# A change to a kernel

A Trainium2 kernel in raw Bass. Each change is traced through the code before it is run; then its result is given, and at the end why.

## The inputs

From the reference program:

~~~python
kernel_name = 'mk_cond_seq_d4_seqx_r2_7553a3'
~~~

The reference program's inputs, by name, type and shape:

~~~text
x: float32 [8, 512, 512]
cond_256: float32 [8, 128]
L0_cond_norm_w: float32 [512, 128]
L0_cond_up_w: float32 [4096, 512]
L0_cond_down_w: float32 [512, 2048]
L1_cond_Wd: float32 [128, 512]
L1_cond_bd: float32 [128]
L1_cond_Wu: float32 [512, 128]
L1_cond_bu: float32 [512]
L1_cond_Wdd: float32 [65536, 128]
L1_cond_bdd: float32 [65536]
L1_cond_Wdu: float32 [65536, 128]
L1_cond_bdu: float32 [65536]
L2_cond_weight: float32 [512]
L2_cond_bias: float32 [512]
L2_cond_lin_w: float32 [512, 128]
L2_cond_lin_b: float32 [512]
L3_cond_attn_gamma_w: float32 [512, 128]
L3_cond_attn_beta_w: float32 [512, 128]
L3_cond_W_q: float32 [512, 512]
L3_cond_W_k: float32 [512, 512]
L3_cond_W_v: float32 [512, 512]
L3_cond_W_o: float32 [512, 512]
L3_cond_attn_alpha_w: float32 [512, 128]
L3_cond_ffn_gamma_w: float32 [512, 128]
L3_cond_ffn_beta_w: float32 [512, 128]
L3_cond_gate_w: float32 [2048, 512]
L3_cond_hidden_w: float32 [2048, 512]
L3_cond_out_w: float32 [512, 2048]
L3_cond_out_b: float32 [512]
L3_cond_ffn_alpha_w: float32 [512, 128]
~~~

## The kernel

This version passes the check below. Parts that the changes do not touch are left out, as marked.

~~~python
from contextlib import ExitStack
import concourse.bass as bass
from concourse import mybir
F32 = mybir.dt.float32
F16 = mybir.dt.float16
BF16 = mybir.dt.bfloat16
ALU = mybir.AluOpType
ACT = mybir.ActivationFunctionType
AX = mybir.AxisListType
P = 128
NB, S, D = 8, 512, 512
C = D // P
FF = 2048
NJ = FF // P
NH, DH = 16, 32
BN = 128
PIECE = 2048
UP_PIECES = 8
DOWN_PIECES = 4
RING = 4
# ... lines 21 to 28 stand in the diff
HY_PER_BATCH = HY_BLOCKS // NB
HY_CHUNKS = HY_PER_BATCH // HY_CHUNK
HY_USES = HY_CHUNKS // RING
HY_BANK = S // (2 * NB)
HY_HALF = HY_PER_BATCH // 2
assert HY_CHUNKS == NJ == UP_HALVES
# ... lines 35 to 39 left out
ROUND = 12582912.0
MAX_SCALE = 64.0
SCORE_SCALE = (NH / D) ** 0.5
G_SCALE = 16.0
assert G_SCALE == W_SCALE
FFN_RING = 2
# ... lines 46 to 49 left out
SQUARE_SLOTS = [7, 11]
SCALE_SLOTS = [10, 14]
HIGH_SLOT = 16
PREP_SLOTS = [0, 1, 2, 3, 4, 6, 9, 10, 13, 14]
# ... lines 54 to 59 stand in the diff
PV_LINB, PV_W, PV_B, PV_BU, PV_OUTB = range(5)
def layer0(nc, t, dram):
    with ExitStack() as ctx:
        def sb(name, shape, dt=F32):
            return ctx.enter_context(nc.sbuf_tensor(name, shape, dt))
        def sem(name):
            return ctx.enter_context(nc.semaphore(name))
        up_hi = sb("up_hi", [P, NJ, C, 2 * P], F16)
        up_lo = sb("up_lo", [P, NJ, C, 2 * P], F16)
        down_q = sb("down_q", [P, NJ, D], BF16)
        ring = sb("ring", [P, RING, HALF])
# ... lines 71 to 73 left out
        x_res = sb("x_res", [P, C, S])
# ... lines 75 to 86 left out
        hyw_hi = sb("hyw_hi", [P, 2, HALF], F16)
        hyw_lo = sb("hyw_lo", [P, 2, HALF], F16)
# ... lines 89 to 92 left out
        abs_sum = sb("abs_sum", [P, DOWN_HALVES])
        abs_tot = sb("abs_tot", [P, 1])
        w_mean = sb("w_mean", [P, 1])
        w_scale = sb("w_scale", [P, 1])
        w_mean127 = sb("w_mean127", [P, 1])
        ps_u = ctx.enter_context(nc.psum_tensor("ps_u", [P, 4, S], F32))
        ps_hy = ctx.enter_context(nc.psum_tensor("ps_hy", [P, 2, S], F32))
        ps_d = ctx.enter_context(nc.psum_tensor("ps_d", [P, S], F32))
# ... lines 101 to 105 left out
        ring_in = [sem(f"ring_in{s}") for s in range(RING)]
        piece_act = sem("piece_act")
        piece_dve = sem("piece_dve")
        consts_set = sem("consts_set")
        cond_split = sem("cond_split")
# ... lines 111 to 118 stand in the diff
        sumsq_ready = sem("sumsq_ready")
        sumsq_done = sem("sumsq_done")
        sqrt_done = sem("sqrt_done")
        rstd_ready = sem("rstd_ready")
# ... lines 123 to 138 left out
        y_ready = sem("y_ready")
        y_stored = sem("y_stored")
        hyw_hi_done = sem("hyw_hi_done")
        hyw_done = sem("hyw_done")
# ... lines 143 to 148 stand in the diff
            @block.sync
            def _(sp):
                sp.dma_start(condw, dram["cond_w"]).then_inc(condw_in, 16)
                sp.dma_start(cond[:], dram["cond"]).then_inc(condw_in, 16)
                sp.dma_start(x_next[:], dram["x"][0]).then_inc(x_next_in, 16)
# ... lines 154 to 170 stand in the diff
                    sp.dma_start(ring[:, k % RING, :],
                                 dram["hyper"][(HY_CHUNKS // 2) * p + k // 2, :, (k % 2) * HALF:(k % 2 + 1) * HALF])\
                        .then_inc(ring_in[k % RING], 16)
                def store_hyper(p, i):
                    sp.wait_ge(hy_copied, 4 * p + (2 * i + 2))
                    sp.dma_start(dram["hyper_out"][p, i], hy_out[:, i, :, :]).then_inc(hy_stored[i], 16)
                def store_y(p):
                    sp.wait_ge(y_ready, C * p + C)
                    sp.dma_start(dram["y"][p], x_res[:]).then_inc(y_stored, 16)
                def batch(b, last):
                    p = b - 1
                    if not (isinstance(b, int) and b == 1):
                        store_y(b - 2)
                        sp.wait_ge(y_stored, 16 * b + (-16))
                    sp.dma_start(x_res[:], dram["x"][p]).then_inc(x_res_in, 16)
                    if not last:
                        sp.wait_ge(h0_ready, C * b + C)
                        sp.dma_start(x_next[:], dram["x"][b + 1]).then_inc(x_next_in, 16)
                    for k in range(RING, HY_CHUNKS):
                        load_hyper(p, k)
                        if k == 13:
                            store_hyper(p, 0)
                    for k in range(RING):
# ... lines 194 to 200 stand in the diff
                batch(NB - 1, True)
                batch_tail = NB - 1
                store_y(NB - 2)
                sp.wait_ge(y_stored, 16 * (NB - 1))
                sp.dma_start(x_res[:], dram["x"][batch_tail]).then_inc(x_res_in, 16)
                for k in range(RING, HY_CHUNKS):
# ... lines 207 to 212 left out
                    sp.wait_ge(hy_stored[i], 16 * NB)
            @block.gpsimd
            def _(pool):
                nc.gpsimd.memset(t["ones"][:], 1.0).then_inc(consts_set, 1)
# ... lines 217 to 237 stand in the diff
                for i in range(8):
                    for c in range(C):
                        last = nc.tensor.matmul(ps_hy[:, 0, (C * i + c) * NB:(C * i + c + 1) * NB],
                                                condw[:, i, c * P:(c + 1) * P], cond[:], start=True, stop=True)
                last.then_inc(cond_done, 1)
                def sum_squares(n):
                    pe.wait_ge(sumsq_ready, n + 1)
                    nc.tensor.matmul(ps_sq[:], t["ones"][:], sumsq[:], start=True, stop=True)\
                        .then_inc(sumsq_done, 1)
                def hyper(p, k):
                    pe.wait_ge(hyw_done, HY_CHUNKS * p + (k + 1))
                    if k % 4 == 0 and not (isinstance(p, int) and p == 0 and k < 8):
                        pe.wait_ge(hy_copied, 4 * p + (k // 4 - 1))
                    for m in range(HY_CHUNK):
# ... lines 252 to 254 left out
                        nc.tensor.matmul(out, hyw_hi[:, k % 2, w], cond_hl[:], start=True, stop=False)
                        mm = nc.tensor.matmul(out, hyw_lo[:, k % 2, w], cond_h0[:], start=False, stop=True)
                    mm.then_inc(hy_mm, 1)
                def spread(p):
                    pe.wait_ge(max_col_ready, p + 1)
                    if not (isinstance(p, int) and p == 0):
                        pe.wait_ge(y_part, C * p)
                    for bank, col in ((ps_d, inv_col), (ps_sq, max_col)):
                        for k in range(4):
                            mm = nc.tensor.matmul(bank[:, k * P:(k + 1) * P],
                                                  col[:, k:k + 1].broadcast_to((P, P)), t["ident"][:],
                                                  start=True, stop=True)
# ... lines 267 to 272 stand in the diff
                    for j in range(NJ):
                        mm = nc.tensor.matmul(ps_d[:], down_q[:, j, c * P:(c + 1) * P], q[:, j, :],
                                              start=(j == 0), stop=(j == NJ - 1))
# ... lines 276 to 282 left out
                def batch(b, last):
                    first = isinstance(b, int) and b == 0
                    for j in range(NJ):
                        if first:
                            pe.wait_ge(piece_dve, j + 1)
                        if j >= 2:
                            pe.wait_ge(h_done, NJ * b + (j - 1))
                        elif not first:
# ... lines 291 to 302 left out
                        if not first:
                            if j == 0:
                                spread(b - 1)
                            else:
                                hyper(b - 1, j - 1)
                            if j in DOWN_SLOTS:
# ... lines 309 to 332 stand in the diff
                batch(NB - 1, True)
                spread(NB - 1)
                for k in range(HY_CHUNKS):
                    hyper(NB - 1, k)
                pe.wait_ge(h_done, NJ * NB)
                for j in range(NJ):
                    if j % 4 == 0:
                        pe.wait_ge(q_ready, 4 * (NB - 1) + j // 4 + 1)
                    for c in range(C):
                        mm = nc.tensor.matmul(ps_u[:, c, :], down_q[:, j, c * P:(c + 1) * P], q[:, j, :],
# ... lines 343 to 346 left out
            def _(act):
                def squares(n):
                    act.wait_ge(x_next_in, 16 * n + 16)
                    for c in range(C):
                        if c < 2:
                            if not (isinstance(n, int) and n == 0):
# ... lines 353 to 356 left out
                def high_parts(n):
                    if not (isinstance(n, int) and n == 0):
# ... lines 359 to 362 left out
                def root(n):
                    act.wait_ge(sumsq_done, n + 1)
                    if not (isinstance(n, int) and n == 0):
                        act.wait_ge(h0_ready, C * n)
                    nc.scalar.activation(rstd[:], ps_sq[:], ACT.Sqrt, bias=t["eps6"][:], scale=1.0 / D)\
                        .then_inc(sqrt_done, 1)
                def piece(n):
                    act.wait_ge(ring_in[n % RING], 16 * (n // RING + 1))
                    nc.scalar.activation(up_hi[:, n, :, :].rearrange("p c f -> p (c f)"),
                                         ring[:, n % RING, :], ACT.Copy, scale=UP_SCALE).then_inc(piece_act, 1)
                def hyper_high(p, k):
                    act.wait_ge(ring_in[k % RING], (16 * HY_USES) * p + 16 * (SETUP_USES + k // RING + 1))
                    if not (isinstance(p, int) and p == 0 and k < 2):
# ... lines 376 to 387 stand in the diff
                squares(0)
                act.wait_ge(cond_done, 1)
                nc.scalar.activation(t["cn"][:].rearrange("p i c b -> p (i c b)"), ps_hy[:, 0, 0:8 * C * NB],
# ... lines 391 to 393 left out
                for c in range(C):
                    nc.scalar.activation(t["tar"][:, c, :], t["cn"][:, CN_LIN, c, :], ACT.Tanh,
                                         bias=t["pvec"][:, PV_LINB, c:c + 1]).then_inc(cond_out, 1)
                root(0)
                piece(0)
                high_parts(0)
                for n in range(1, AHEAD):
                    piece(n)
                def batch(b, last):
                    first = isinstance(b, int) and b == 0
                    for j in range(NJ):
                        act.wait_ge(up_done, NJ * b + (j + 1))
                        if j >= 2:
                            act.wait_ge(h_done, NJ * b + (j - 1))
                        elif not first:
                            act.wait_ge(h_done, NJ * b)
                        nc.scalar.activation(gelu[:, j % 2, :], ps_u[:, 2 * (j % 2) + 1, :], ACT.Gelu,
                                             scale=1.0 / (UP_SCALE * ACT_SCALE)).then_inc(gelu_done, 1)
# ... lines 412 to 420 stand in the diff
                            hyper_high(b - 1, j)
                        if j == 11 and not last:
# ... lines 423 to 428 stand in the diff
                batch(1, False)
                with act.Fori(2, NB - 1) as b:
                    batch(b, False)
# ... lines 432 to 436 left out
            def _(dve):
                def add_squares(n):
                    dve.wait_ge(square_done, C * n + 2)
                    if not (isinstance(n, int) and n == 0):
                        dve.wait_ge(sumsq_done, n)
                    nc.vector.tensor_tensor(sumsq[:], tmp[:, 0, :], tmp[:, 1, :], ALU.add).then_inc(square_used, 2)
                    for c in range(2, C):
                        dve.wait_ge(square_done, C * n + (c + 1))
                        dve.wait_ge(square_used, C * n + c)
                        nc.vector.tensor_tensor(sumsq[:], sumsq[:], tmp[:, c % 2, :], ALU.add)\
                            .then_inc(square_used, 1)
                    dve.wait_ge(square_used, C * n + C)
                    dve.sem_inc(sumsq_ready, 1)
                def normalise(n):
                    dve.wait_ge(sqrt_done, n + 1)
                    nc.vector.reciprocal(rstd[:], rstd[:]).then_inc(rstd_ready, 1)
                    dve.wait_ge(rstd_ready, n + 1)
                    for c in range(C):
                        nc.vector.scalar_tensor_tensor(out=x_next[:, c, :], in0=x_next[:, c, :],
                                                       scalar=t["cn"][:, CN_NORM, c, bass.ds(n, 1)],
                                                       in1=rstd[:], op0=ALU.mult, op1=ALU.mult)\
# ... lines 458 to 463 left out
                def piece(n):
                    dve.wait_ge(piece_act, n + 1)
                    nc.vector.scalar_tensor_tensor(out=up_lo[:, n, :, :].rearrange("p c f -> p (c f)"),
# ... lines 467 to 477 stand in the diff
                                                   scalar=HW_SCALE, in1=hyw_hi[:, k % 2, :],
                                                   op0=ALU.mult, op1=ALU.subtract).then_inc(hyw_done, 1)
                def hyper_out(p, i):
                    dve.wait_ge(hy_mm, HY_CHUNKS * p + (4 * i + 4))
                    if not (isinstance(p, int) and p == 0):
                        dve.wait_ge(hy_stored[i // 2], 16 * p)
                    first = (i % 2) * HY_BANK
                    nc.vector.tensor_reduce(hy_out[:, i // 2, :, first:first + HY_BANK],
                                            ps_hy[:, i % 2, :].rearrange("p (m k b) -> p b m k", k=2, b=NB),
                                            AX.X, ALU.add).then_inc(hy_copied, 1)
                def track_max(b, g):
                    first, end = MAX_GROUPS[g], MAX_GROUPS[g + 1]
# ... lines 490 to 492 left out
                    nc.vector.tensor_reduce(max_row[:] if g else run_max[:],
                                            h[:, first:end, :].rearrange("p j s -> p s j"), AX.X, ALU.max,
                                            apply_absolute_value=True).then_inc(max_step, 1)
# ... lines 496 to 498 left out
                def max_columns(b):
                    dve.wait_ge(max_turned, b + 1)
                    nc.vector.tensor_reduce(max_col[:], ps_sq[:].rearrange("p (k s) -> p k s", k=4), AX.X, ALU.max)\
# ... lines 502 to 505 left out
                    nc.vector.reciprocal(inv_col[:], max_col[:]).then_inc(max_col_ready, 1)
                def quantise(p, g):
                    part = h[:, 4 * g:4 * g + 4, :]
                    if g == 0:
                        dve.wait_ge(max_spread, p + 1)
                        if not (isinstance(p, int) and p == 0):
                            dve.wait_ge(down_done, C * p)
                    nc.vector.scalar_tensor_tensor(out=part, in0=part, scalar=127.0,
                                                   in1=ps_d[:].unsqueeze(1).broadcast_to((P, 4, S)),
                                                   op0=ALU.mult, op1=ALU.mult).then_inc(scaled, 1)
                    dve.wait_ge(scaled, 4 * p + (g + 1))
                    nc.vector.tensor_scalar(q[:, 4 * g:4 * g + 4, :], part, ROUND, ROUND,
                                            ALU.add, ALU.subtract).then_inc(q_ready, 1)
                def y_chunk(p, c, src):
# ... lines 520 to 525 left out
                    nc.vector.scalar_tensor_tensor(out=y_tmp[:], in0=src, scalar=w_mean127[:],
                                                   in1=y_max[:], op0=ALU.mult, op1=ALU.mult).then_inc(y_part, 1)
                    dve.wait_ge(y_part, C * p + (c + 1))
                    nc.vector.tensor_tensor(x_res[:, c, :], y_tmp[:], x_res[:, c, :], ALU.add).then_inc(y_ready, 1)
                dve.wait_ge(cond_split, 1)
                nc.vector.scalar_tensor_tensor(out=cond_hl[:, NB:2 * NB], in0=cond[:], scalar=HC_SCALE,
                                               in1=cond_hl[:, 0:NB], op0=ALU.mult, op1=ALU.subtract)\
# ... lines 533 to 539 left out
                nc.vector.tensor_scalar(cn[:, CN_NORM], cn[:, CN_NORM], 1.0, ACT_SCALE, ALU.add, ALU.mult)\
                    .then_inc(derived, 1)
                nc.vector.tensor_tensor(t["w2"][:], pv[:, PV_W, :], pv[:, PV_W, :], ALU.mult).then_inc(derived, 1)
                nc.vector.tensor_tensor(t["tar"][:], t["tar"][:], row(PV_B), ALU.add).then_inc(derived, 1)
                dve.wait_ge(derived, 3)
                nc.vector.tensor_tensor(t["tar"][:], t["tar"][:], row(PV_W), ALU.mult).then_inc(derived, 1)
                dve.wait_ge(derived, 4)
                nc.vector.tensor_tensor(t["tar"][:], t["tar"][:], row(PV_B), ALU.add).then_inc(derived, 1)
                nc.vector.tensor_scalar(cn[:, CN_AA], cn[:, CN_AA], 1.0 / W_SCALE, None, ALU.mult).then_inc(derived, 1)
                nc.vector.tensor_tensor(t["outb"][:], cn[:, CN_FA], row(PV_OUTB), ALU.mult).then_inc(derived, 1)
                dve.wait_ge(derived, 7)
                nc.vector.tensor_copy(t["ident16"][:], t["ident"][:]).then_inc(derived, 1)
                nc.vector.scalar_tensor_tensor(out=t["base"][:], in0=base_b, scalar=0.1, in1=t["base"][:],
                                               op0=ALU.mult, op1=ALU.add).then_inc(derived, 1)
                dve.wait_ge(derived, 9)
                piece(0)
                normalise(0)
                low_parts(0)
                for n in range(1, AHEAD):
                    piece(n)
                def batch(b, last):
                    first = isinstance(b, int) and b == 0
                    for j in range(NJ):
                        if not first and j in QUANT_SLOTS:
                            quantise(b - 1, QUANT_SLOTS.index(j))
                        dve.wait_ge(gelu_done, NJ * b + (j + 1))
                        if not first and j % 4 == 0:
                            dve.wait_ge(q_ready, 4 * b + (j // 4 - 3))
                        nc.vector.scalar_tensor_tensor(out=h[:, j, :], in0=ps_u[:, 2 * (j % 2), :],
                                                       scalar=1.0 / (UP_SCALE * ACT_SCALE), in1=gelu[:, j % 2, :],
                                                       op0=ALU.mult, op1=ALU.mult).then_inc(h_done, 1)
                        if first:
                            if j + AHEAD < UP_HALVES:
                                piece(j + AHEAD)
                        else:
                            hyper_low(b - 1, j)
                            if j in (5, 9, 13):
                                hyper_out(b - 1, (j - 5) // 4)
                            if j - 1 in DOWN_SLOTS:
                                y_chunk(b - 1, DOWN_SLOTS.index(j - 1), ps_d[:])
                        if j in MAX_GROUPS[1:-1]:
                            track_max(b, MAX_GROUPS.index(j) - 1)
                        if j == 11 and not last:
# ... lines 583 to 607 stand in the diff
                batch(0, False)
                batch(1, False)
                with dve.Fori(2, NB - 1) as b:
                    batch(b, False)
# ... lines 612 to 621 left out
def layers123(nc, t, dram):
    with ExitStack() as ctx:
        def sb(name, shape, dt=F32):
            return ctx.enter_context(nc.sbuf_tensor(name, shape, dt))
        def sem(name):
            return ctx.enter_context(nc.semaphore(name))
        w_hi = sb("w_hi", [P, 4, C, D], F16)
        w_lo = sb("w_lo", [P, 4, C, D], F16)
# ... lines 630 to 638 left out
        wb = sb("wb", [P, 2, D])
# ... lines 640 to 655 left out
        ps_s = ctx.enter_context(nc.psum_tensor("ps_s", [P, 4, S], F32))
# ... lines 657 to 716 left out
        with nc.Block() as block:
            @block.sync
            def _(sp):
                sp.dma_start(xa[:], dram["y"][0]).then_inc(x1_in, 16)
                sp.dma_start(raw[:], dram["hyper_out"][:, :, :, 0, :].rearrange("a i p m -> p (a i) m"))\
                    .then_inc(raw_in, 16)
                def store_residual(n):
                    sp.wait_ge(a_part, C * n + C)
                    sp.dma_start(dram["x3"][n], xa[:]).then_inc(x3_stored, 16)
# ... lines 726 to 733 left out
                for i in range(4):
                    if i >= 2:
                        sp.wait_ge(w_lo_done, i - 1)
                    sp.dma_start(prob[:, i % 2, :, :], dram["w_attn"][i]).then_inc(w_in[i % 2], 16)
# ... lines 738 to 740 left out
                def batch(b, last):
                    if not (isinstance(b, int) and b == 0):
                        sp.wait_ge(x4_stored, 16 * b)
                    sp.dma_start(xr[:], dram["x3"][b]).then_inc(xr_in, 16)
# ... lines 745 to 756 left out
                    sp.dma_start(dram["x4"][b], xr[:]).then_inc(x4_stored, 16)
# ... lines 758 to 763 left out
            def _(pool):
                nc.gpsimd.memset(mean[:], 1.0 / D).then_inc(presets, 1)
# ... lines 766 to 769 left out
                def add_chunks(n, k):
                    if k == 0:
                        src = xa
                        pool.wait_ge(x2_done, C * n + C)
                    else:
                        src = sq
                        pool.wait_ge(sq_done, 2 * n + k)
                    nc.gpsimd.tensor_tensor(pair[:], src[:, 0:2, :], src[:, 2:4, :], ALU.add).then_inc(pair_done, 1)
                    pool.wait_ge(pair_done, 3 * n + k + 1)
                    nc.gpsimd.tensor_tensor(total[:], pair[:, 0, :], pair[:, 1, :], ALU.add).then_inc(total_ready, 1)
                def normalise(b, g):
# ... lines 781 to 784 left out
                    nc.gpsimd.tensor_tensor(n[:, 0, :], n[:, 0, :], n[:, 1, :], ALU.add).then_inc(nrm_step, 1)
                    pool.wait_ge(nrm_inv, C * b + g + 1)
                    pool.wait_ge(nrm_step, 12 * b + 3 * g + 1)
                    nc.gpsimd.tensor_tensor(n[:, 0, :], n[:, 0, :], n[:, 2, :], ALU.mult).then_inc(nrm_step, 1)
# ... lines 789 to 938 left out
            def _(act):
                def relu(n):
                    act.wait_ge(prep_mm, PREP_STEPS * n + 1)
                    nc.scalar.activation(dn[:], ps_m[:], ACT.Relu, bias=t["bd"][:]).then_inc(dn_done, 1)
                    act.wait_ge(dn_done, n + 1)
                    act.sem_inc(m_free, 1)
# ... lines 945 to 950 left out
                def root(n, k):
# ... lines 952 to 955 left out
                    act.sem_inc(m_free, 1)
# ... lines 957 to 959 left out
                def project(n):
# ... lines 961 to 963 left out
                    for m in range(12):
                        act.wait_ge(qkv_mm, 12 * n + m + 1)
                        if m < 8:
                            dst, src = halves[:, 2 * (m // 4), m % 4, :], ps_s[:, m % 4, :]
                        else:
                            dst = vs[:, m % 4, :, 0:DH]
                            src = ps_s[:, m % 4, :].rearrange("p (h d) -> p h d", d=DH)
                        nc.scalar.activation(dst, src, ACT.Copy, scale=1.0 / W_SCALE).then_inc(qkv_hi, 1)
# ... lines 972 to 986 left out
                def batch(b, last):
                    if not last:
                        act.wait_ge(x3_stored, 16 * b + 16)
                        act.dma_start(xa[:], dram["y"][b + 1]).then_inc(x1_in, 16)
# ... lines 991 to 993 left out
                    for i in range(NH + 3):
# ... lines 995 to 1020 left out
                        if i < NH:
# ... lines 1022 to 1025 left out
                            act.sem_inc(m_free, 1)
# ... lines 1027 to 1043 left out
            def _(dve):
                def adapter_weights(n):
# ... lines 1046 to 1048 left out
                    nc.vector.scalar_tensor_tensor(out=wb[:].rearrange("p a d -> p (a d)"),
# ... lines 1050 to 1052 left out
                                                   op0=ALU.mult, op1=ALU.add).then_inc(wb_done, 1)
                def adapter_out(n, c):
                    dve.wait_ge(prep_mm, PREP_STEPS * n + c + 2)
                    nc.vector.scalar_tensor_tensor(out=xa[:, c, :], in0=ps_m[:], scalar=t["pvec"][:, PV_BU, c:c + 1],
                                                   in1=xa[:, c, :], op0=ALU.add, op1=ALU.add).then_inc(x2_done, 1)
                    dve.wait_ge(x2_done, C * n + c + 1)
                    dve.sem_inc(m_free, 1)
                def centre(n):
# ... lines 1061 to 1065 left out
                    dve.sem_inc(m_free, 1)
                def inverse(n, k):
# ... lines 1068 to 1070 left out
                    nc.vector.reciprocal(invert_col[:], root_col[:]).then_inc(inv_done, 1)
                def scale_by_inverse(n, k):
# ... lines 1073 to 1077 left out
                    dve.sem_inc(m_free, 1)
                def condition(n, k):
                    dst = xa if k == 0 else sq
                    for c in range(C):
                        if k == 0:
                            scale, bias = t["w2"][:, c:c + 1], t["tar"][:, c, bass.ds(n, 1)]
                        else:
                            scale, bias = t["cn"][:, CN_AG, c, bass.ds(n, 1)], t["cn"][:, CN_AB, c, bass.ds(n, 1)]
                        nc.vector.tensor_scalar(dst[:, c, :], dst[:, c, :], scale, bias, ALU.mult, ALU.add)\
                            .then_inc(x3_part if k == 0 else a_part, 1)
                    if k == 0:
                        dve.wait_ge(x3_part, C * n + C)
                        dve.sem_inc(x3_done, 1)
# ... lines 1091 to 1093 left out
                def project(n):
                    for m in range(12):
                        dve.wait_ge(qkv_hi, 12 * n + m + 1)
                        src = ps_s[:, m % 4, :]
                        if m < 8:
                            dst, hi = halves[:, 2 * (m // 4) + 1, m % 4, :], halves[:, 2 * (m // 4), m % 4, :]
                        else:
                            dst, hi = vs[:, m % 4, :, DH:2 * DH], vs[:, m % 4, :, 0:DH]
                            src = src.rearrange("p (h d) -> p h d", d=DH)
                        nc.vector.scalar_tensor_tensor(out=dst, in0=src, scalar=1.0 / W_SCALE, in1=hi,
                                                       op0=ALU.mult, op1=ALU.subtract).then_inc(qkv_lo, 1)
# ... lines 1105 to 1108 left out
                def o_low(b, g):
# ... lines 1110 to 1113 left out
                    dve.sem_inc(o_done, 1)
# ... lines 1115 to 1129 left out
                def batch(b, last):
                    for i in range(NH + 2):
                        if i < NH:
                            for f in range(2):
# ... lines 1134 to 1136 left out
                                nc.vector.tensor_reduce(q_max[:, 2 * f:2 * f + 2], ps_s[:, 2 * f:2 * f + 2, :],
                                                        AX.X, ALU.max).then_inc(max_half, 1)
# ... lines 1139 to 1144 left out
                            nc.vector.scalar_tensor_tensor(out=neg_max[:, :, 1], in0=q_max[:],
                                                           scalar=-1.0 / MAX_SCALE, in1=neg_max[:, :, 0],
                                                           op0=ALU.mult, op1=ALU.subtract).then_inc(neg_ready, 1)
# ... lines 1148 to 1191 left out
def layer3_ffn(nc, t, dram):
    with ExitStack() as ctx:
        def sb(name, shape, dt=F32):
            return ctx.enter_context(nc.sbuf_tensor(name, shape, dt))
        def sem(name):
            return ctx.enter_context(nc.semaphore(name))
# ... lines 1198 to 1201 left out
        ring = sb("ring_c", [P, FFN_RING, PIECE])
        x_next = sb("x_next_c", [P, C, S])
        x_res = sb("x_res_c", [P, C, S])
# ... lines 1205 to 1216 left out
        ring_in = [sem(f"ring_in_c{s}") for s in range(FFN_RING)]
# ... lines 1218 to 1240 left out
        with nc.Block() as block:
            @block.sync
            def _(sp):
                sp.dma_start(x_next[:], dram["x4"][0]).then_inc(x_next_in, 16)
                for n in range(FFN_PIECES):
                    if n >= FFN_RING:
                        sp.wait_ge(piece_lo, n - FFN_RING + 1)
                    src = dram["gate_hidden"][n] if n < UP_PIECES else dram["out_w"][n - UP_PIECES]
                    sp.dma_start(ring[:, n % FFN_RING, :], src).then_inc(ring_in[n % FFN_RING], 16)
                def batch(b, last):
                    if not (isinstance(b, int) and b == 0):
                        sp.wait_ge(y_stored, 16 * b)
                    sp.dma_start(x_res[:], dram["x4"][b]).then_inc(x_res_in, 16)
                    if not last:
                        sp.wait_ge(f_ready, C * b + C)
                        sp.dma_start(x_next[:], dram["x4"][b + 1]).then_inc(x_next_in, 16)
                    sp.wait_ge(y_ready, C * b + C)
                    sp.dma_start(dram["out"][b], x_res[:]).then_inc(y_stored, 16)
# ... lines 1259 to 1267 left out
                    nc.tensor.matmul(ps_sq[:], t["ones"][:], sumsq[:], start=True, stop=True)\
# ... lines 1269 to 1309 left out
            def _(act):
# ... lines 1311 to 1326 left out
                def piece(n):
                    act.wait_ge(ring_in[n % FFN_RING], 16 * (n // FFN_RING + 1))
# ... lines 1329 to 1362 left out
            def _(dve):
                def add_squares(n):
                    dve.wait_ge(square_done, C * n + 2)
                    nc.vector.tensor_tensor(sumsq[:], tmp[:, 0, :], tmp[:, 1, :], ALU.add).then_inc(square_used, 2)
# ... lines 1367 to 1372 left out
                    dve.sem_inc(sumsq_ready, 1)
                def normalise(n):
                    dve.wait_ge(sqrt_done, n + 1)
                    nc.vector.reciprocal(rstd[:], rstd[:]).then_inc(rstd_ready, 1)
                    dve.wait_ge(rstd_ready, n + 1)
                    for c in range(C + 1):
                        if c < C:
# ... lines 1380 to 1382 left out
                            nc.vector.tensor_tensor(part, x_next[:, c, :], rstd[:], ALU.mult).then_inc(n_done, 1)
# ... lines 1384 to 1391 left out
                def piece(n):
# ... lines 1393 to 1397 left out
                    nc.vector.scalar_tensor_tensor(out=part(gh_lo, out_lo), in0=ring[:, n % FFN_RING, :],
                                                   scalar=W_SCALE, in1=part(gh_hi, out_hi),
                                                   op0=ALU.mult, op1=ALU.subtract).then_inc(piece_lo, 1)
# ... lines 1401 to 1405 left out
                def batch(b, last):
                    for j in range(NJ + 1):
                        if j < NJ:
# ... lines 1409 to 1411 left out
                            nc.vector.scalar_tensor_tensor(out=g[:, j % 2, :], in0=ps_u[:, 2 * (j % 2), :],
                                                           scalar=1.0 / (W_SCALE * G_SCALE), in1=silu[:, j % 2, :],
                                                           op0=ALU.mult, op1=ALU.mult).then_inc(g_done, 1)
# ... lines 1415 to 1421 left out
                    for c in range(C):
                        nc.vector.tensor_scalar(x_res[:, c, :], x_res[:, c, :], t["outb"][:, c, bass.ds(b, 1)], None,
                                                ALU.add).then_inc(bias_added, 1)
# ... lines 1425 to 1436 left out
INPUTS = ["x", "cond", "ident", "cond_w", "pvec", "bd", "base_w", "base_b", "up", "down", "hyper",
          "w_attn", "gate_hidden", "out_w"]
def program(nc, ins, out):
    dram = dict(zip(INPUTS, ins))
    dram["out"] = out
    dram["y"] = nc.dram_tensor("y", [NB, P, C, S], F32, kind="Internal").ap()
    dram["x3"] = nc.dram_tensor("x3", [NB, P, C, S], F32, kind="Internal").ap()
    dram["x4"] = nc.dram_tensor("x4", [NB, P, C, S], F32, kind="Internal").ap()
    dram["hyper_out"] = nc.dram_tensor("hyper_out", [NB, 2, P, NB, HY_HALF], F32, kind="Internal").ap()
# ... lines 1446 to 1454 left out
def kernel(**a):
# ... lines 1456 to 1493 left out
    for name in INPUTS:
# ... lines 1495 to 1497 left out
        ins.append(nc.dram_tensor(f"in_{name}", v.shape, mybir.dt.from_np(v.dtype), kind="ExternalInput").ap())
# ... lines 1499 to 1503 left out
~~~

## The check

Each version is built for the chip and then run in the instruction-level simulator with its race detector on. The run must end, and the outputs must be finite and agree with the reference within bounds. A version can fail by a data race, a semaphore race, a deadlock, NaN or inf, wrong values, a read of memory that it has not written, or a refusal by the build. The simulator fills memory that was never written with NaN and refuses most reads of bytes that still belong to an earlier tile.

## Change 1, to the kernel above

~~~diff
--- before.py
+++ after.py
@@ -21,8 +21,10 @@
 HALF = PIECE // 2
 UP_HALVES = 2 * UP_PIECES
 DOWN_HALVES = 2 * DOWN_PIECES
-SETUP_HALVES = UP_HALVES + 2 * DOWN_HALVES
+SIDE = 4
+SETUP_HALVES = UP_HALVES + DOWN_HALVES - SIDE
 SETUP_USES = SETUP_HALVES // RING
+TERNARY_ORDER = [0, 1, 4, 5, 6, 7, 2, 3]
 AHEAD = 3
 HY_BLOCKS = 2 * BN * C
 HY_CHUNK = HALF // P
@@ -54,6 +56,7 @@
 NORM_SLOTS = [8, 12, 16]
 MAX_GROUPS = [0, 4, 8, 12, 15, 16]
 MAX_STEPS = 2 * (len(MAX_GROUPS) - 1) - 1
+TERNARY_SLOTS = {15: [0, 1], 16: [2, 3], 17: [4, 5], 18: [6, 7]}
 QUANT_SLOTS = [0, 2, 4, 6]
 DOWN_SLOTS = [8, 10, 12]
 CN_NORM, CN_LIN, CN_AG, CN_AB, CN_AA, CN_FG, CN_FB, CN_FA = range(8)
@@ -111,8 +114,12 @@
         cond_done = sem("cond_done")
         cond_out = sem("cond_out")
         derived = sem("derived")
+        abs_done = sem("abs_done")
         wsum = sem("wsum")
         wstep = sem("wstep")
+        side_in = sem("side_in")
+        ternary_pool = sem("ternary_pool")
+        ternary_dve = sem("ternary_dve")
         down_ready = sem("down_ready")
         square_done = sem("square_done")
         square_used = sem("square_used")
@@ -143,6 +150,12 @@
         hy_mm = sem("hy_mm")
         hy_copied = sem("hy_copied")
         hy_stored = [sem(f"hy_stored{i}") for i in range(2)]
+        minus_round = sb("minus_round", [P, 1])
+        side = [hyw_hi[:].rearrange("p k m -> p (k m)").bitcast(F32),
+                hyw_lo[:].rearrange("p k m -> p (k m)").bitcast(F32)] + \
+               [x_res[:, 2 * i:2 * i + 2, :].rearrange("p c s -> p (c s)") for i in range(2)]
+        def down_half(n):
+            return side[n] if n < SIDE else ring[:, (UP_HALVES + n - SIDE) % RING, :]
         condw = h[:, 0:8, :]
         base_b = h[:, 8:10, :]
         with nc.Block() as block:
@@ -154,17 +167,20 @@
                 for dst, src in ((t["ident"][:], "ident"), (t["pvec"][:], "pvec"), (t["bd"][:], "bd"),
                                  (t["base"][:], "base_w"), (base_b, "base_b")):
                     sp.dma_start(dst, dram[src]).then_inc(const_in, 16)
+                def half_piece(name, n):
+                    return dram[name][n // 2, :, (n % 2) * HALF:(n % 2 + 1) * HALF]
                 for n in range(SETUP_HALVES):
                     if n >= RING:
                         sp.wait_ge(piece_act, n - RING + 1)
                         sp.wait_ge(piece_dve, n - RING + 1)
-                    m = n if n < UP_HALVES else (n - UP_HALVES) % DOWN_HALVES
-                    src = dram["up" if n < UP_HALVES else "down"][m // 2, :, (m % 2) * HALF:(m % 2 + 1) * HALF]
-                    sp.dma_start(ring[:, n % RING, :], src).then_inc(ring_in[n % RING], 16)
-                    if n == UP_HALVES:
+                    sp.dma_start(ring[:, n % RING, :],
+                                 half_piece("up", n) if n < UP_HALVES else half_piece("down", n - UP_HALVES + SIDE))\
+                        .then_inc(ring_in[n % RING], 16)
+                    if n in range(6, 6 + SIDE):
+                        sp.dma_start(side[n - 6], half_piece("down", n - 6)).then_inc(side_in, 16)
+                    if n == UP_HALVES - 1:
                         sp.wait_ge(h0_ready, C)
                         sp.dma_start(x_next[:], dram["x"][1]).then_inc(x_next_in, 16)
-                sp.wait_ge(piece_dve, SETUP_HALVES)
                 def load_hyper(p, k):
                     if not (isinstance(p, int) and p == 0 and k < RING):
                         sp.wait_ge(hyw_done, HY_CHUNKS * p + (k - RING + 1))
@@ -194,7 +210,9 @@
                         load_hyper(b, k)
                     store_hyper(p, 1)
                 for k in range(RING):
+                    sp.wait_ge(down_ready, TERNARY_ORDER.index(SIDE + k) + 1)
                     load_hyper(0, k)
+                sp.wait_ge(down_ready, DOWN_HALVES)
                 batch(1, False)
                 with sp.Fori(2, NB - 1) as b:
                     batch(b, False)
@@ -217,21 +235,11 @@
                 nc.gpsimd.memset(t["eps6"][:], 1e-6).then_inc(consts_set, 1)
                 nc.gpsimd.memset(t["eps5"][:], 1e-5).then_inc(consts_set, 1)
                 nc.gpsimd.memset(cond_h0[:, NB:2 * NB], 0.0).then_inc(consts_set, 1)
+                nc.gpsimd.memset(minus_round[:], -ROUND).then_inc(consts_set, 1)
                 pool.wait_ge(wstep, 4)
-                for n in range(DOWN_HALVES):
-                    m = UP_HALVES + DOWN_HALVES + n
-                    piece = ring[:, m % RING, :]
-                    pool.wait_ge(ring_in[m % RING], 16 * (m // RING + 1))
-                    nc.gpsimd.tensor_scalar(piece, piece, w_scale[:], ROUND, ALU.mult, ALU.add)\
-                        .then_inc(down_ready, 1)
-                    pool.wait_ge(down_ready, 3 * n + 1)
-                    nc.gpsimd.tensor_scalar(piece, piece, -ROUND, 1.0, ALU.add, ALU.mult)\
-                        .then_inc(down_ready, 1)
-                    pool.wait_ge(down_ready, 3 * n + 2)
-                    nc.gpsimd.tensor_scalar(down_q[:, 2 * n:2 * n + 2, :].rearrange("p j d -> p (j d)"), piece,
-                                            1.0, -1.0, ALU.min, ALU.max).then_inc(down_ready, 1)
-                    pool.wait_ge(down_ready, 3 * n + 3)
-                    nc.gpsimd.memset(abs_tot[:], 0.0).then_inc(piece_dve, 1)
+                for n in TERNARY_ORDER:
+                    nc.gpsimd.tensor_scalar(down_half(n), down_half(n), w_scale[:], 1.0, ALU.mult, ALU.min)\
+                        .then_inc(ternary_pool, 1)
             @block.tensor
             def _(pe):
                 pe.wait_ge(condw_in, 32)
@@ -267,6 +275,8 @@
                     mm.then_inc(max_spread, 1)
                 def down(p, c):
                     if c == 0:
+                        if isinstance(p, int) and p == 0:
+                            pe.wait_ge(down_ready, DOWN_HALVES)
                         pe.wait_ge(q_ready, 4 * p + 4)
                     else:
                         pe.wait_ge(y_part, C * p + c)
@@ -309,24 +319,23 @@
                                 down(b - 1, DOWN_SLOTS.index(j))
                         if j == 13 and not last:
                             sum_squares(b + 1)
-                    if first:
-                        pe.wait_ge(wstep, 1)
-                        nc.tensor.matmul(ps_d[:, 0:1], t["ones"][:], abs_tot[:], start=True, stop=True)\
-                            .then_inc(wsum, 1)
-                    else:
+                        if first and j == 14:
+                            pe.wait_ge(wstep, 1)
+                            nc.tensor.matmul(ps_d[:, 0:1], t["ones"][:], abs_tot[:], start=True, stop=True)\
+                                .then_inc(wsum, 1)
+                    if not first:
                         hyper(b - 1, NJ - 1)
                         down(b - 1, C - 1)
                     if not last:
                         pe.wait_ge(sqrt_done, b + 2)
                     turn(b)
-                pe.wait_ge(consts_set, 4)
+                pe.wait_ge(consts_set, 5)
                 sum_squares(0)
                 pe.wait_ge(cond_out, 1)
                 pe.wait_ge(const_in, 80)
                 pe.wait_ge(cond_split, 3)
                 batch(0, False)
                 pe.wait_ge(wstep, 2)
-                pe.wait_ge(down_ready, 3 * DOWN_HALVES)
                 batch(1, False)
                 with pe.Fori(2, NB - 1) as b:
                     batch(b, False)
@@ -376,12 +385,17 @@
                         act.wait_ge(hy_mm, HY_CHUNKS * p + (k - 1))
                     nc.scalar.activation(hyw_hi[:, k % 2, :], ring[:, k % RING, :], ACT.Copy, scale=HW_SCALE)\
                         .then_inc(hyw_hi_done, 1)
+                def ternary(i):
+                    n = TERNARY_ORDER[i]
+                    act.wait_ge(ternary_dve, i + 1)
+                    nc.scalar.activation(down_q[:, 2 * n:2 * n + 2, :].rearrange("p j d -> p (j d)"), down_half(n),
+                                         ACT.Identity, bias=minus_round[:]).then_inc(down_ready, 1)
                 def keep_max(p):
                     act.wait_ge(max_spread, p + 1)
                     if not (isinstance(p, int) and p == 0):
                         act.wait_ge(y_part, C * p)
                     nc.scalar.activation(y_max[:], ps_sq[:], ACT.Copy).then_inc(y_max_ready, 1)
-                act.wait_ge(consts_set, 4)
+                act.wait_ge(consts_set, 5)
                 act.wait_ge(condw_in, 32)
                 nc.scalar.activation(cond_hl[:, 0:NB], cond[:], ACT.Copy, scale=HC_SCALE).then_inc(cond_split, 1)
                 nc.scalar.activation(cond_h0[:, 0:NB], cond[:], ACT.Copy, scale=HC_SCALE).then_inc(cond_split, 1)
@@ -412,9 +426,6 @@
                         if first:
                             if j + AHEAD < UP_HALVES:
                                 piece(j + AHEAD)
-                            if j + AHEAD == UP_HALVES:
-                                act.wait_ge(piece_act, UP_HALVES)
-                                act.sem_inc(piece_act, 2 * DOWN_HALVES)
                         else:
                             if j == 0:
                                 keep_max(b - 1)
@@ -423,6 +434,9 @@
                             squares(b + 1)
                         if j == 13 and not last:
                             root(b + 1)
+                        if first or isinstance(b, int) and b == 1:
+                            for i in TERNARY_SLOTS.get(b * NJ + j, []):
+                                ternary(i)
                     if not last:
                         high_parts(b + 1)
                 batch(0, False)
@@ -467,11 +481,26 @@
                                                    in0=ring[:, n % RING, :], scalar=UP_SCALE,
                                                    in1=up_hi[:, n, :, :].rearrange("p c f -> p (c f)"),
                                                    op0=ALU.mult, op1=ALU.subtract).then_inc(piece_dve, 1)
-                def abs_piece(n):
-                    m = UP_HALVES + n
-                    dve.wait_ge(ring_in[m % RING], 16 * (m // RING + 1))
-                    nc.vector.tensor_reduce(abs_sum[:, n:n + 1], ring[:, m % RING, :], AX.X, ALU.add,
-                                            apply_absolute_value=True).then_inc(piece_dve, 1)
+                def abs_half(n):
+                    m = UP_HALVES + n - SIDE
+                    if n < SIDE:
+                        dve.wait_ge(side_in, 16 * SIDE)
+                    else:
+                        dve.wait_ge(ring_in[m % RING], 16 * (m // RING + 1))
+                    nc.vector.tensor_reduce(abs_sum[:, n:n + 1], down_half(n), AX.X, ALU.add,
+                                            apply_absolute_value=True).then_inc(abs_done, 1)
+                def down_scale():
+                    dve.wait_ge(wsum, 1)
+                    nc.vector.tensor_scalar(w_mean[:], ps_d[:, 0:1], 1.0 / (FF * D), 1e-5, ALU.mult, ALU.max)\
+                        .then_inc(wstep, 1)
+                    dve.wait_ge(wstep, 2)
+                    nc.vector.tensor_scalar(w_mean127[:], w_mean[:], 1.0 / 127.0, None, ALU.mult).then_inc(wstep, 1)
+                    nc.vector.reciprocal(w_scale[:], w_mean[:]).then_inc(wstep, 1)
+                    dve.wait_ge(wstep, 4)
+                def ternary(i):
+                    half = down_half(TERNARY_ORDER[i])
+                    dve.wait_ge(ternary_pool, i + 1)
+                    nc.vector.tensor_scalar(half, half, -1.0, ROUND, ALU.max, ALU.add).then_inc(ternary_dve, 1)
                 def hyper_low(p, k):
                     dve.wait_ge(hyw_hi_done, HY_CHUNKS * p + (k + 1))
                     nc.vector.scalar_tensor_tensor(out=hyw_lo[:, k % 2, :], in0=ring[:, k % RING, :],
@@ -583,25 +612,23 @@
                             add_squares(b + 1)
                         if j == 13 and not last:
                             normalise(b + 1)
-                        if first and j >= NJ - 2:
-                            for n in range(4):
-                                abs_piece(4 * (j - NJ + 2) + n)
+                        if first:
+                            if 9 <= j < 9 + SIDE:
+                                abs_half(j - 9)
+                            if j == 13:
+                                for n in range(SIDE, DOWN_HALVES):
+                                    abs_half(n)
+                                dve.wait_ge(abs_done, DOWN_HALVES)
+                                nc.vector.tensor_reduce(abs_tot[:], abs_sum[:], AX.X, ALU.add).then_inc(wstep, 1)
+                            if j == 14:
+                                down_scale()
+                        if first or isinstance(b, int) and b == 1:
+                            for i in TERNARY_SLOTS.get(b * NJ + j, []):
+                                ternary(i)
                     track_max(b, len(MAX_GROUPS) - 2)
-                    if first:
-                        dve.wait_ge(piece_dve, UP_HALVES + DOWN_HALVES)
-                        nc.vector.tensor_reduce(abs_tot[:], abs_sum[:], AX.X, ALU.add).then_inc(wstep, 1)
                     if not last:
                         low_parts(b + 1)
-                    if first:
-                        dve.wait_ge(wsum, 1)
-                        nc.vector.tensor_scalar(w_mean[:], ps_d[:, 0:1], 1.0 / (FF * D), 1e-5, ALU.mult, ALU.max)\
-                            .then_inc(wstep, 1)
-                        dve.wait_ge(wstep, 2)
-                        nc.vector.tensor_scalar(w_mean127[:], w_mean[:], 1.0 / 127.0, None, ALU.mult)\
-                            .then_inc(wstep, 1)
-                        nc.vector.reciprocal(w_scale[:], w_mean[:]).then_inc(wstep, 1)
-                        dve.wait_ge(wstep, 4)
-                    else:
+                    if not first:
                         hyper_out(b - 1, 3)
                         y_chunk(b - 1, C - 1, ps_d[:])
                     max_columns(b)
~~~

### Trace

1. Hunks in order.
 - Constants: `SIDE = 4`, `SETUP_HALVES` becomes 16 + 8 - 4 = 20, `SETUP_USES` becomes 5, and `TERNARY_ORDER` and `TERNARY_SLOTS` are new.
 - New semaphores `abs_done`, `side_in`, `ternary_pool`, `ternary_dve`; new buffer `minus_round`.
 - `side` puts down halves 0 to 3 into `hyw_hi`, `hyw_lo` and two halves of `x_res`; `down_half(n)` places halves 4 to 7 in ring slots.
 - SP: the down weights are loaded once, the `x_next` load moves to n == 15, and each first `load_hyper(0, k)` is gated on `down_ready`.
 - Pool: scale and min only, in place, with `ternary_pool`.
 - PE: the wait on `down_ready` moves into `down`; the abs-sum matmul into `ps_d` moves to j == 14 of batch 0; `consts_set` goes to 5.
 - ACT: `ternary(i)` writes `down_q`; the bulk `sem_inc` of `piece_act` is removed.
 - DVE: `abs_half`, `down_scale` and `ternary` are placed at slots j = 9 to 15 of batch 0 and the early slots of batch 1.

2. Sizes of the aliases. `hyw_hi` is [P, 2, 1024] F16, which is 4096 bytes per partition, or 1024 F32 after the bitcast. `x_res[:, 2i:2i+2, :]` is 2 * 512 = 1024 F32. Each holds one half of HALF = 1024 elements. The growth in SBUF is `minus_round`, 4 bytes of data per partition, so no space sum is needed.

3. Constant count. The printed Pool memsets are `ones`, `eps6`, `eps5`, `cond_h0` and now `minus_round`, five increments of `consts_set`. The waits by PE and ACT for 5 cover `minus_round` before ACT uses it as a bias.

4. Setup loads on SP. Does the side load hit live data? At n = 6 to 9, SP writes `hyw_hi`, `hyw_lo` and `x_res`. Apart from the in-place steps of the ternary chain itself, their first printed other writers are `hyper_high(0, 0)`, `hyper_low(0, 0)` and the load in `batch(1, False)`, all later. `dve.wait_ge(side_in, 16 * SIDE)` waits for all 64, so no intermediate count is taken as completion. That meets the Trainium skill's DMA page, where only the full increment means the data has landed.

5. Setup progress. n = 15 waits for 12 pieces; ACT `piece(11)` is issued at j = 8. Then `sp.wait_ge(h0_ready, C)` is met by DVE's `low_parts(0)`, before slot 0. `squares(1)` at j = 11 therefore gets its `x_next`. n = 16 to 19 wait for pieces 13 to 16; `piece(15)` comes at j = 12 on ACT and DVE. DVE at j = 13 runs `abs_half(4)` to `abs_half(7)` with m = 16 to 19, slots 0 to 3, `ring_in` at 16 * 5 = 80. All can be met.

6. Scale. DVE at j = 13 waits `abs_done` 8, then raises `wstep` to 1. PE at j = 14 waits for 1, and its matmul raises `wsum`. DVE at j = 14 runs `down_scale`: `wstep` 2, then 4. Could PE hold DVE up here? DVE at j = 14 needs `gelu_done` 15, which needs the up matmuls of j = 14; the new matmul stands at the end of the j loop body. Part of that body is left out, but the new lines come after `if j == 13 and not last`. `ps_d` has no earlier use in batch 0 on the printed lines. This closes.

7. Ternary chain. Pool starts after `wstep` 4, so after every abs read. Pool issues in order 0, 1, 4, 5, 6, 7, 2, 3. DVE `ternary(i)` waits `ternary_pool` i + 1 and ACT `ternary(i)` waits `ternary_dve` i + 1. Could a later Pool increment meet an earlier wait? Pool is strict FIFO on its instructions, and each step increments by one. At slot 15 (b = 0, j = 15), i = 0 and 1 handle halves 0 and 1, giving `down_ready` 2.

8. Gate on the first hyper loads. SP runs `sp.wait_ge(down_ready, TERNARY_ORDER.index(SIDE + k) + 1)`. For k = 0, index(4) = 2, so the wait is for 3. Half 4 lies in ring slot (16 + 4 - 4) % 4 = 0, the same slot that `load_hyper(0, 0)` overwrites, so the gate protects live bytes. For k = 1, 2, 3 the waits are 4, 5, 6.
 The third increment of `down_ready` comes from ACT `ternary(2)`. `TERNARY_SLOTS` puts i = 2 and 3 at slot 16, which is b = 1, j = 0.

9. Does ACT reach `ternary(2)` before it needs that load? The ACT body at b = 1, j = 0 is, in order: `act.wait_ge(up_done, ...)`, the gelu, then the `else` branch with `keep_max(b - 1)` and `hyper_high(b - 1, j)`, then the squares and root tests, and only then
 `for i in TERNARY_SLOTS.get(b * NJ + j, []): ternary(i)`.
 `hyper_high` stands at the indentation of `if j == 0:`, so it runs for j = 0 too.
 `hyper_high(0, 0)` waits `ring_in[0]` for 16 * HY_USES * 0 + 16 * (SETUP_USES + 0 + 1) = 16 * 6 = 96.

10. Who can bring `ring_in[0]` to 96? Setup loads in slot 0 are n = 0, 4, 8, 12, 16, five of them, giving 80. The side loads increment `side_in`, not `ring_in`. The sixth increment is `load_hyper(0, 0)` itself, on SP behind the wait for `down_ready` 3. The printed increment of `down_ready` is ACT's alone; the Pool increments were removed. Before slot 16 only two have been made.
 So ACT waits at `hyper_high(0, 0)` for SP, and SP waits for ACT's `ternary(2)`, which follows in the same ACT stream. A wait ahead in a queue blocks what follows, since ScalarE is strict FIFO. The cycle depends on no timing.

11. Could the slot arithmetic be off by one in the code's favour? NJ = 2048 / 128 = 16, so `b * NJ + j` = 15 is the last slot of batch 0 and 16 the first of batch 1. The `first or isinstance(b, int) and b == 1` test admits both. Only i = 0 and 1 run in batch 0. The cycle stands.
 DVE also stops there: `hyper_low(0, 0)` waits `hyw_hi_done` 1 ahead of its own `ternary(2)`, so a second cycle passes through DVE.

12. Races met before the stall. `hyw_hi` and `hyw_lo` would be rewritten only behind the SP gate at 3, after ACT's reads of halves 0 and 1. `x_res` is reloaded only after `sp.wait_ge(down_ready, DOWN_HALVES)`. `abs_tot` now has DVE as its printed writer. In-place writes of the ring by Pool and DVE follow one another by semaphore. Nothing found earlier ranks above the stall. The operands look legal: SBUF on Pool, [P, 1] scalars, an F32 write by DVE, BF16 `down_q` by ACT.

13. Weighing. The one certain fault is the cycle at the start of batch 1: ACT `hyper_high(0, 0)` needs `ring_in[0]` at 96, SP needs `down_ready` at 3, and ACT's third increment lies after the wait. It occurs on every schedule, with no race or refusal visible before it. The forecast is that the run stops with engines waiting on each other.

Verdict before the run: it deadlocks (chance of passing: 3 in 100).

### Result

The version deadlocked.

~~~text
DeadlockException: Deadlock detected!
simulate(): machine quiescent with 55 timeline(s) still parked — deadlock:
  core 0 I-1000: parked on SemWait { wait: SyncWait { sync_type: semaphore, id: 147, ant_name: Some("hyw_done"), wait_mode: sem_ge_imm, wait_value: Some(1), wait_reg: None }, receive_overhead_ns: 29 }
  core 0 I-1018: parked on DeviceA
~~~

## Trying a fix

Steps 9 to 11 found this cycle. The message's `hyw_done` wait for 1 fits PE's `hyper(0, 0)`, starved behind DVE's `hyper_low(0, 0)`; its second entry is cut. `ternary(2)` must precede batch 1, so it moves to slot 15 on both engines.

~~~diff
--- before.py
+++ after.py
@@ -57,5 +57,5 @@
 MAX_GROUPS = [0, 4, 8, 12, 15, 16]
 MAX_STEPS = 2 * (len(MAX_GROUPS) - 1) - 1
-TERNARY_SLOTS = {15: [0, 1], 16: [2, 3], 17: [4, 5], 18: [6, 7]}
+TERNARY_SLOTS = {15: [0, 1, 2], 16: [3], 17: [4, 5], 18: [6, 7]}
 QUANT_SLOTS = [0, 2, 4, 6]
 DOWN_SLOTS = [8, 10, 12]
~~~

`down_ready` now reaches 3 in slot 15, before `hyper_high(0, 0)` in slot 16. The next gates, 4, 5 and 6, are met in slots 16, 17 and 17, before their uses in 17, 18 and 19; the count of 8 comes in slot 18, before slot 20 needs it. Issue order, aliases and totals stay the same. The remaining risk is a race or wrong value in the overlaid buffers or left-out lines, which the stall could have hidden. Chance of passing: 88 in 100.

The patched version passed the check.

The run confirms that the patched version ends without a race or wrong values in the simulator; it was not run on a chip. The patch cures both cycles. Two phrases need correction. "must precede batch 1": it need only precede `hyper_high(0, 0)` and `hyper_low(0, 0)`. "Issue order" does change: `ternary(2)` now stands ahead of `high_parts(1)` on ACT and of the last `track_max` and `low_parts(1)` on DVE.

## Why change 1 failed

The rule is from the code: a wait must not stand before the only instruction, in the same stream, that can lead to its release. Before the change, Pool's `piece_dve` increments released the first hyper loads, and no call in batch 1 stood in their way. The Trainium skill's strict FIFO for ScalarE and VectorE suggests that a chip would hang too (not run).

The trace in hindsight. Steps 8 to 10 decided it: the gate at 3, the order inside slot 16, and 80 against 96. Step 11's second cycle through DVE also holds, and the patched version removes it with the same line, since both engines read `TERNARY_SLOTS`. Step 5's `h0_ready` increments rest on left-out lines, as does part of the batch body that step 6 relies on. The passing run bears out in the simulator the aliases, the `ps_d` matmul and the operands that steps 2, 6 and 12 closed.

To carry over. When a load is newly gated on work that a compute engine does, check that this work stands in that engine's stream before its first wait that needs the load, directly or through another engine. Repeat the check on each engine in the chain that does the work.
